# A change to a kernel

A Trainium2 kernel in raw Bass. Each change is traced through the code before it is run; then its result is given, and at the end why.

## The inputs

From the reference program:

~~~python
kernel_name = 'mk_sandwich_d1_jaxref_r4_17c95f'
~~~

The reference program's inputs, by name, type and shape:

~~~text
L0_attn_hidden_states: float32 [2, 2048, 256]
L0_attn_Wq: float32 [256, 256]
L0_attn_bq: float32 [256]
L0_attn_Wk: float32 [256, 256]
L0_attn_bk: float32 [256]
L0_attn_Wv: float32 [256, 256]
L0_attn_bv: float32 [256]
L0_attn_Wo: float32 [768, 256]
L0_attn_bo: float32 [256]
L0_attn_Wg: float32 [256, 3]
L0_attn_bg: float32 [3]
L0_attn_Wc: float32 [1024, 256]
L0_attn_bc: float32 [256]
L0_attn_Ws: float32 [256, 1]
L0_attn_bs: float32 [1]
L0_ffn_wqkv: float32 [2, 256, 1536]
L0_ffn_q_scale: float32 [2, 64]
L0_ffn_k_scale: float32 [2, 64]
L0_ffn_wo: float32 [2, 512, 256]
L0_ffn_ln_g: float32 [2, 256]
L0_ffn_ln_b: float32 [2, 256]
L0_ffn_w1: float32 [2, 256, 1364]
L0_ffn_b1: float32 [2, 1364]
L0_ffn_w2: float32 [2, 682, 256]
L0_ffn_b2: float32 [2, 256]
~~~

## The kernel

This version passes the check below. Parts that the changes do not touch are left out, as marked.

~~~python
from contextlib import ExitStack
import numpy as np
import concourse.bass as bass
from concourse import mybir
ALU = mybir.AluOpType
ACT = mybir.ActivationFunctionType
F32 = mybir.dt.float32
F32R = mybir.dt.float32r
AX_X = mybir.AxisListType.X
P = 128
B, N, D = 2, 2048, 256
DC = D // P
NB = B * N // P
BPB = N // P
GB = 4
NG = NB // GB
GPB = NG // B
GT = GB * P
RATIO, SEL, WIN = 4, 128, 64
# ... lines 20 to 25 stand in the diff
QK_SCALE = 8.0
HID = 682
FC = 6
FW = 114
BIG = 1e25
MARK = -3.4e38
# ... lines 32 to 35 left out
def hs_slot(t):
    return t + t // BPB
def build(nc, x0, Wq, bq, Wk, bk, Wv, bv, Wo, bo, Wg, bg, Wc, bc, Ws, bs,
          wqkv, q_scale, k_scale, wo, ln_g, ln_b, w1, b1, w2, b2, rope_base, out):
    with ExitStack() as ctx:
        base = [(nc.sbuf_base + 63) // 64 * 64]
        def place(name, shape, dt=F32):
            size = 4 * int(np.prod(shape[1:]))
            at = base[0]
            base[0] += (size + 31) // 32 * 32
            assert base[0] <= nc.sbuf_top, (name, base[0])
            return nc.alloc_sbuf_tensor_at(name, shape, dt, offset=at)
        def sem(name):
            return ctx.enter_context(nc.semaphore(name))
        x_sb = place("x_sb", [P, NB, D])
        hs_attn = place("hs_attn", [P, NB + B, P])
        hs_ffn = place("hs_ffn", [P, NB + B, P])
        ident = place("ident", [P, P])
# ... lines 54 to 56 left out
        neg_half = place("neg_half", [P, 16])
        warm = place("warm", [P, 1])
        raw = place("raw", [P, 3, 1536])
# ... lines 60 to 92 left out
        pT = place("pT", [P, 2, 4 * P])
        oT = place("oT", [P, INNER // P, P])
        base[0] = rope_at
# ... lines 96 to 99 left out
        base[0] = work_base
# ... lines 101 to 107 left out
        base[0] = wqkv_at
# ... lines 109 to 113 left out
        base[0] = stage0_base
        xnT = place("xnT", [P, DC, B * N])
        wq_sb = place("wq_sb", [P, DC, D])
        wk_sb = place("wk_sb", [P, DC, D])
        wv_sb = place("wv_sb", [P, DC, D])
        wc_sb = place("wc_sb", [P, RATIO * DC, D])
        wo3_sb = place("wo3_sb", [P, 3 * DC, D])
        wsg_sb = place("wsg_sb", [P, DC, 36])
        bsg_sb = place("bsg_sb", [P, 1])
        bqkc_sb = place("bqkc_sb", [P, 3, DC])
        bv_bc = place("bv_bc", [P, D])
        bo_bc = place("bo_bc", [P, D])
        rows = place("rows", [64, N])
        left = place("left", [64, N])
        place_row = place("place_row", [64, N])
        top8 = place("top8", [64, 8])
        iota1 = place("iota1", [P, P])
        turned = raw[:, 2, 0:BPB * 64].rearrange("p (c n) -> p c n", n=64)
# ... lines 132 to 137 stand in the diff
        x_in = place("x_in", [P, 2, GB, D])
        xn_st = place("xn_st", [P, GB, D])
# ... lines 140 to 161 stand in the diff
        kTc = place("kTc", [P, DC, NCOMP])
        vc = place("vc", [P, NCOMP // P, D])
        pc = place("pc", [P, NCOMP])
        pTc = place("pTc", [P, NCOMP // P, NCOMP])
# ... lines 166 to 171 stand in the diff
        phase_done = sem("phase_done")
        waited = sem("waited")
# ... lines 174 to 185 left out
            return type(n) is not int or 0 <= n - lag < NB
        def follows(b, n):
# ... lines 188 to 193 stand in the diff
            eng.drain().then_inc(phase_done, 1)
        def await_phase(eng, n):
# ... lines 196 to 200 left out
        w_loaded = sem("w_loaded")
# ... lines 202 to 204 left out
        l_stat_step = sem("l_stat_step")
        l_eps = sem("l_eps")
# ... lines 207 to 213 stand in the diff
        m_scaled = sem("m_scaled")
        m_norm = sem("m_norm")
        x1_made = sem("x1_made")
        x1_stats = sem("x1_stats")
        x1_aggr = sem("x1_aggr")
        x1_step = sem("x1_step")
        x1_root = sem("x1_root")
        x_made = sem("x_made")
# ... lines 222 to 226 left out
        x1_stored = sem("x1_stored")
        hs_moved = sem("hs_moved")
        row_t_ps = sem("row_t_ps")
# ... lines 230 to 251 stand in the diff
        pos_ps = sem("pos_ps")
        pos_ready = sem("pos_ready")
# ... lines 254 to 331 left out
        small_loaded = sem("small_loaded")
# ... lines 333 to 340 left out
        x0_b = x0.rearrange("b (t p) d -> (b t) p d", p=P)
        out_b = out.rearrange("b (t p) d -> (b t) p d", p=P)
        def group_of(dram, g):
            return dram[bass.ds(g * GB, GB), :, :].rearrange("t p d -> p t d")
        def col(v):
# ... lines 346 to 352 stand in the diff
        @block.sync
        def _(sp):
            def load_rope_operands(lay):
# ... lines 356 to 362 stand in the diff
                sp.sem_inc(started, 1)
            sp.wait_ge(rows_zero, 2)
# ... lines 365 to 369 left out
            for w_sb, w in ((wq_sb, Wq), (wk_sb, Wk), (wv_sb, Wv)):
                sp.dma_start(w_sb[:], w.rearrange("(c p) n -> p c n", p=P)).then_inc(w_loaded, 16)
            sp.dma_start(wo3_sb[:], Wo.rearrange("(c p) n -> p c n", p=P)).then_inc(w_loaded, 16)
# ... lines 373 to 378 stand in the diff
                for i in range(2):
                    sp.wait_ge(l_norm, u * (2 * GB) + (i + 1) * GB)
                    sp.dma_start(x_in[:, i], group_of(x0_b, u * 2 + 2 + i)).then_inc(x_loaded[i], 16)
            sp.dma_start(raw[:, 0:2], wqkv[0].rearrange("(c p) n -> p c n", p=P)).then_inc(raw_attn, 16)
            end_phase(sp, 1)
# ... lines 384 to 409 stand in the diff
            for lay in range(DEPTH):
                end_phase(sp, 4 + 4 * lay)
                sp.dma_start(wo_sb[:], wo[lay].rearrange("(c p) n -> p c n", p=P)).then_inc(wo_loaded, 16)
                sp.dma_start(ln_gb[:, 0], col(ln_g[lay])).then_inc(wo_loaded, 16)
                sp.dma_start(ln_gb[:, 1], col(ln_b[lay])).then_inc(wo_loaded, 16)
# ... lines 415 to 417 left out
                sp.dma_start(b2_sb[:], b2[lay].rearrange("(o n) -> o n", o=1).broadcast_to([P, D])).then_inc(wo_loaded, 16)
                sp.dma_start(raw[:, 0:2, 0:2 * HID], w1[lay].rearrange("(c p) n -> p c n", p=P)).then_inc(raw_ffn, 16)
                raw_w2 = raw[:, 2, :].rearrange("p (c n) -> p c n", n=D)
# ... lines 421 to 469 left out
        def _(pool):
# ... lines 471 to 502 left out
            def inverse_root(var, out_ap, eps, ready, n_ready, stepped, n_step, done, width):
                pool.wait_ge(ready, n_ready)
                settle(pool)
                pool.tensor_scalar(out_ap, var, eps, None, ALU.add).then_inc(stepped, 1)
                pool.wait_ge(stepped, n_step)
                settle(pool)
                pool.tensor_tensor(out_ap, out_ap, neg_half[:, 0:width], ALU.pow).then_inc(done, 1)
            with pool.Fori(0, NG // 2) as u:
                for i in range(2):
                    g = u * 2 + i
                    inverse_root(l_mv[:, i, :, 1], l_rstd[:, i], 1e-5, l_stats, (g + 1) * GB, l_eps, g + 1, l_rs, GB)
            end_phase(pool, 1)
            for b in range(B):
                pool.wait_ge(sel_used, (b + 1) * BPB)
# ... lines 517 to 551 stand in the diff
                settle(pool)
                pool.tensor_scalar(sc_x[:, 0, 0], qk_sc[:, 0], -QK_SCALE, None, ALU.mult).then_inc(sc_made, 1)
                pool.tensor_copy(sc_x[:, 0, 1], qk_sc[:, 1]).then_inc(sc_made, 1)
                for i, s in ((0, QK_SCALE), (1, -1.0)):
# ... lines 556 to 562 stand in the diff
                end_phase(pool, 4 + 4 * lay)
                k0 = lay * NB
                def stage_h(b):
# ... lines 566 to 569 left out
                    pool.tensor_copy(h_in[:, 0], x_sb[:, b, 0:P]).then_inc(h_staged, 1)
                    pool.tensor_copy(h_in[:, 1], hs_attn[:, b + b // BPB, :]).then_inc(h_staged, 1)
# ... lines 572 to 677 left out
        def _(act):
            act.wait_ge(consts_ready, 1)
            act.activation(warm[:], warm[:], ACT.Exp).then_inc(gate_exp, 1)
            for b in range(B):
                with act.Fori(0, GPB) as gg:
                    g = gg + b * GPB
                    for c in range(DC):
                        act.wait_ge(xnT_ps, 1 + 2 * g + c + 1)
                        settle(act)
                        act.activation(xnT[:, c, bass.ds(g * GT, GT)], bank[:, c], ACT.Copy).then_inc(xnT_ready, 1)
# ... lines 688 to 691 left out
                    act.activation(rows[32 * b:32 * b + 4, bass.ds(gg * GT, GT)], bank[32 * b:32 * b + 4, 2],
                                   ACT.Identity, bias=bsg_sb[32 * b:32 * b + 4, :]).then_inc(rows_ready, 1)
            end_phase(act, 1)
            act.wait_ge(row_t_ready, 1)
# ... lines 696 to 701 stand in the diff
                    if T == NCOMP:
                        act.activation(tokT[:, m, 0:T], bank[:, m, 0:T], ACT.Identity, bias=bqkc_sb[:, 2, m:m + 1]).then_inc(tok_ready, 1)
                    else:
                        act.activation(tokT[:, m, 0:T], bank[:, m, 0:T], ACT.Copy).then_inc(tok_ready, 1)
                for i, dst in enumerate((qTc, kTc)):
                    for m in range(DC):
                        act.wait_ge(com_qk_ps, 4 * job + 2 * i + m + 1)
                        act.activation(dst[:, m, 0:T], bank[:, 2 + 2 * i + m, 0:T], ACT.Identity, bias=bqkc_sb[:, i, m:m + 1]).then_inc(com_qk, 1)
                for qb in range(T // P):
                    act.wait_ge(com_nm, n0 + qb + 1)
                    act.activation(pc[:, 0:T], bank[:, 6, 0:T], ACT.Exp, bias=c_max[:, 1:2], scale=SCALE, accum_out=c_max[:, 2:3]).then_inc(com_e, 1)
                    act.wait_ge(com_pt_ps, n0 + qb + 1)
                    act.activation(pTc[:, 0:T // P, qb * P:(qb + 1) * P], bank[:, 7, 0:T].rearrange("p (k q) -> p k q", q=P), ACT.Copy).then_inc(com_pt, 1)
# ... lines 715 to 756 stand in the diff
                act.activation(wqkv_hi[:, c], raw[:, c], ACT.Copy).then_inc(split_hi, 1)
            for lay in range(DEPTH):
                act.wait_ge(x_made, NB)
                act.activation(kT[:, :, 1], zero[:, 0:1, None].broadcast_to([P, HEADS // 2, P]), ACT.Copy).then_inc(kv_zero, 1)
                act.activation(v_sb[:, 1], zero[:].broadcast_to([P, INNER]), ACT.Copy).then_inc(kv_zero, 1)
# ... lines 762 to 969 left out
        def _(pe):
            pe.wait_ge(consts_ready, 1)
            pe.wait_ge(w_small, 16 * 8)
            for b in range(B):
                with pe.Fori(0, GPB) as gg:
                    g = gg + b * GPB
                    pe.wait_ge(l_norm, (g + 1) * GB)
                    for c in range(DC):
                        if c == 0:
                            pe.wait_ge(xnT_ready, 1 + 2 * g)
                        for i in range(GB):
                            tr = pe.transpose(bank[:, c, i * P:(i + 1) * P], xn_st[:, i, c * P:(c + 1) * P], ident[:])
                        tr.then_inc(xnT_ps, 1)
                    pe.wait_ge(xnT_ready, 1 + 2 * g + 2)
                    pe.wait_ge(rows_ready, 1 + g)
                    for c in range(DC):
                        mm = pe.matmul(bank[0:36, 2], wsg_sb[:, c], xnT[:, c, bass.ds(g * GT, GT)],
                                       start=(c == 0), stop=(c == DC - 1))
                    mm.then_inc(rows_ps, 1)
            end_phase(pe, 1)
            for c in range(BPB):
# ... lines 991 to 996 stand in the diff
                    for m in range(DC):
                        for c in range(DC):
                            mm = pe.matmul(bank[:, 2 + 2 * i + m, 0:T], w_sb[:, c, m * P:(m + 1) * P], tokT[:, c, 0:T], start=(c == 0), stop=(c == DC - 1))
                        mm.then_inc(com_qk_ps, 1)
                for kb in range(T // P):
                    for c in range(DC):
                        mm = pe.matmul(bank[:, kb // 2, (kb % 2) * D:(kb % 2 + 1) * D], tokT[:, c, kb * P:(kb + 1) * P], wv_sb[:, c],
                                       start=(c == 0), stop=(c == DC - 1))
                mm.then_inc(com_v_ps, 1)
                pe.wait_ge(com_qk, 4 * (job + 1))
                for qb in range(T // P):
                    n = n0 + qb
                    pe.wait_ge(com_e, n)
                    for c in range(DC):
                        mm = pe.matmul(bank[:, 6, 0:T], qTc[:, c, qb * P:(qb + 1) * P], kTc[:, c, 0:T], start=(c == 0), stop=(c == DC - 1))
# ... lines 1012 to 1014 left out
                    for kb in range(T // P):
                        tr = pe.transpose(bank[:, 7, kb * P:(kb + 1) * P], pc[:, kb * P:(kb + 1) * P], ident[:])
# ... lines 1017 to 1023 left out
            for job, (T, b, at, n0) in enumerate(JOBS):
# ... lines 1025 to 1035 left out
                else:
                    if b == 0:
# ... lines 1038 to 1040 left out
                        for c in range(BPB):
                            tr = pe.transpose(bank[:, 6 + c // 8, (c % 8) * 64:(c % 8) * 64 + 64], place_row[:, c * P:(c + 1) * P], ident[0:64, 0:64])
                        tr.then_inc(pos_ps, 1)
                    for c in range(BPB):
                        n = b * BPB + c
                        pe.wait_ge(sel_made, n + 1)
                        for m in range(DC):
                            mm = pe.matmul(bank[:, m, 0:P], x_sb[:, n, m * P:(m + 1) * P], sel_m[:, n % 2], start=(c == 0), stop=(c == BPB - 1))
# ... lines 1049 to 1052 left out
                attend(job, T, at, n0)
            pe.wait_ge(com_c, len(JOBS))
            for n in range(B * (NCOMP // P)):
                b, qb = divmod(n, NCOMP // P)
                if n:
                    pe.wait_ge(com_add, n)
                terms = [(cT[:, m, n * P:(n + 1) * P], m) for m in range(DC)]
                if qb == 0:
                    at = B * NCOMP + b * P
                    terms += [(cT[:, m, at:at + P], DC + m) for m in range(DC)]
                for i, (c_ap, row) in enumerate(terms):
                    mm = pe.matmul(bank[:, 6, 0:D], c_ap, wo3_sb[:, row], start=(i == 0), stop=(i == len(terms) - 1))
# ... lines 1065 to 1113 stand in the diff
                k0 = lay * NB
                def transposes(b):
# ... lines 1116 to 1411 left out
        def _(dve):
# ... lines 1413 to 1466 left out
            for job, (T, b, at, n0) in enumerate(JOBS):
# ... lines 1468 to 1493 left out
                for qb in range(T // P):
# ... lines 1495 to 1501 left out
                    dve.tensor_scalar(c_max[:, 1:2], c_max[:, 0:1], -SCALE, None, ALU.mult).then_inc(com_nm, 1)
                    dve.wait_ge(com_e, n + 1)
                    dve.reciprocal(c_max[:, 3:4], c_max[:, 2:3]).then_inc(com_f, 1)
                    dve.wait_ge(com_f, 2 * n + 1)
                    which = 0 if T == NCOMP else 1
                    dve.tensor_tensor(c_max[:, 3:4], c_max[:, 3:4], gate[:, qb, b, which:which + 1], ALU.mult).then_inc(com_f, 1)
                    dve.wait_ge(com_f, 2 * n + 2)
                    dve.tensor_scalar(pc[:, 0:T], pc[:, 0:T], c_max[:, 3:4], None, ALU.mult).then_inc(com_p, 1)
            for n in range(B * (NCOMP // P)):
                b, qb = divmod(n, NCOMP // P)
                dve.wait_ge(com_o, n + 1)
                dve.wait_ge(bo_added, b + 1)
                dve.tensor_tensor(x_sb[:, b * BPB + qb], bank[:, 6, 0:D], x_sb[:, b * BPB + qb], ALU.add).then_inc(com_add, 1)
# ... lines 1515 to 1599 stand in the diff
                dve.wait_ge(split_hi, c + 1)
                dve.tensor_tensor(wqkv_lo[:, c], raw[:, c], wqkv_hi[:, c], ALU.subtract)
            for lay in range(DEPTH):
                dve.wait_ge(sc_made, 18 + 6 * (lay + 1))
                cs = raw[:, 2, 0:BPB * 64].rearrange("p (t k d) -> p t k d", t=BPB, k=2)
                for i in range(2):
# ... lines 1606 to 1612 stand in the diff
                k0 = lay * NB
                def lo(b):
# ... lines 1615 to 1622 left out
                    dve.tensor_tensor(hT_lo[:], bank[:, 3, 0:2 * P].rearrange("p (c t) -> p c t", c=DC), hT_hi[:], ALU.subtract).then_inc(hT_lo_ready, 1)
# ... lines 1624 to 1940 left out
    base = (half + 0.4 * DH).astype(np.float64) / (1.4 * DH)
    scale = base[None, :] ** (((t - N // 2) / 64.0).astype(np.float64))[:, None]
# ... lines 1943 to 1955 left out
    args.append(nc.dram_tensor("rope_base", arrays["rope_base"].shape, F32, kind="ExternalInput").ap())
# ... lines 1957 to 1960 left out
~~~

## The check

Each version is built for the chip and then run in the instruction-level simulator with its race detector on. The run must end, and the outputs must be finite and agree with the reference within bounds. A version can fail by a data race, a semaphore race, a deadlock, NaN or inf, wrong values, a read of memory that it has not written, or a refusal by the build. The simulator fills memory that was never written with NaN and refuses most reads of bytes that still belong to an earlier tile.

## Change 1, to the kernel above

~~~diff
--- before.py
+++ after.py
@@ -20,6 +20,8 @@
 NCOMP = N // RATIO
 SCALE = 0.25
 WK = WIN + WIN // 2
+UT = 4 * WIN + WIN // 2
+LATE = 2
 ROUNDS = SEL // 8
 DEPTH, HEADS, DH = 2, 8, 64
 INNER = HEADS * DH
@@ -132,6 +134,9 @@
         gate = place("gate", [P, BPB, B, 3])
         gsum = place("gsum", [P, BPB, B])
         mask_win = place("mask_win", [P, WK])
+        wp_sb = place("wp_sb", [P, DC, D])
+        bp_bc = raw[:, 2, BPB * 64:BPB * 64 + D]
+        bv_col = place("bv_col", [P, DC])
         after_const = base[0]
         base[0] = max(after_const, work_base)
         after_const = base[0]
@@ -140,22 +145,25 @@
         l_bst = place("l_bst", [P, 2, GB, 6])
         l_mv = place("l_mv", [P, 2, GB, 2])
         l_rstd = place("l_rstd", [P, 2, GB])
-        x0_in = x_in[:].rearrange("p a b d -> p (a b) d")
-        m_bst = place("m_bst", [P, 6])
-        m_mv = place("m_mv", [P, 2])
-        m_t = place("m_t", [P, 6])
-        m_scale = place("m_scale", [P, 1])
-        f_bst1 = place("f_bst1", [P, 6])
-        f_mv1 = place("f_mv1", [P, 2])
-        f_r = place("f_r", [P, 1])
-        xw = place("xw", [P, DC, WK])
-        qTw = place("qTw", [P, DC, 2, WIN])
-        kTw = place("kTw", [P, DC, WK])
-        vw = place("vw", [P, D])
-        pw = place("pw", [P, WK])
-        w_max = place("w_max", [P, 4])
-        pTw = place("pTw", [P, P])
-        cTw = place("cTw", [P, DC, P])
+        base[0] = after_const
+        x0_in = place("x0_in", [P, 4, GB, D])
+        hs_st = hs_ffn[:, 9:17, :].rearrange("p (a b) d -> p a b d", a=2)
+        xs_st = place("xs_st", [P, GB, D])
+        m_bst = place("m_bst", [P, 2, 6])
+        m_mv = place("m_mv", [P, 2, GB, 2])
+        m_t = place("m_t", [P, 2, GB])
+        m_scale = place("m_scale", [P, 2, GB])
+        m_shift = place("m_shift", [P, 2, GB])
+        f_bst1 = place("f_bst1", [P, 2, 6])
+        f_mv1 = place("f_mv1", [P, 2, GB, 2])
+        f_r = place("f_r", [P, 2, GB])
+        f_shift = place("f_shift", [P, 2, GB])
+        qTw = place("qTw", [P, 2, DC, 4, 2, WIN])
+        kTw = place("kTw", [P, 2, DC, UT])
+        vw = place("vw", [P, 2, D])
+        pw = place("pw", [P, 2, WK])
+        w_max = place("w_max", [P, 4, 4])
+        pTw = place("pTw", [P, 2, P])
         base[0] = after_const
         tokT = place("tokT", [P, DC, NCOMP])
         qTc = place("qTc", [P, DC, NCOMP])
@@ -166,6 +174,8 @@
         c_max = place("c_max", [P, 4])
         sel_m = place("sel_m", [P, 2, P])
         cT = place("cT", [P, DC, B * NCOMP + B * P])
+        wvT = cT[:, 0, 0:DC * D].rearrange("p (c m) -> p c m", c=DC)
+        bv_rep = cT[:, 1, 0:DC * P].rearrange("p (c m) -> p c m", c=DC)
         bank = ctx.enter_context(nc.psum_tensor("bank", [P, 8, 512], F32))
         x1_dram = nc.dram_tensor("x1_scratch", [NB, P, D], F32, kind="Internal").ap()
         consts_ready = sem("consts_ready")
@@ -188,6 +198,8 @@
             return type(b) is not int or b >= n
         def later(b, n):
             return min(b + n, NB - 1) if type(b) is int else b + n
+        def sin_operand(lay):
+            return pT[:] if lay else hs_ffn[:, 1:9, :].rearrange("p (a s) n -> p a (s n)", a=2)
         def settle(eng):
             eng.sem_inc(waited, 1)
         def arrive(eng):
@@ -207,7 +219,7 @@
         l_rs = sem("l_rs")
         l_norm = sem("l_norm")
         l_copied = sem("l_copied")
-        x0_loaded = sem("x0_loaded")
+        x0_loaded = [sem(f"x0_loaded{i}") for i in range(4)]
         m_stats = sem("m_stats")
         m_aggr = sem("m_aggr")
         m_step = sem("m_step")
@@ -230,22 +242,19 @@
         row_t_ready = sem("row_t_ready")
         gate_step = sem("gate_step")
         gate_exp = sem("gate_exp")
-        win_x = sem("win_x")
-        win_q_ps = sem("win_q_ps")
-        win_k_ps = sem("win_k_ps")
+        wp_ps = sem("wp_ps")
+        wp_ready = sem("wp_ready")
+        win_qk_ps = sem("win_qk_ps")
+        win_qk = sem("win_qk")
         win_v_ps = sem("win_v_ps")
-        win_q = sem("win_q")
-        win_k = sem("win_k")
         win_v = sem("win_v")
         win_s = sem("win_s")
         win_m = sem("win_m")
         win_e = sem("win_e")
         win_f = sem("win_f")
-        win_p = sem("win_p")
+        shift_made = sem("shift_made")
         win_pt_ps = sem("win_pt_ps")
         win_pt = sem("win_pt")
-        win_c_ps = sem("win_c_ps")
-        win_c = sem("win_c")
         win_o = sem("win_o")
         win_add = sem("win_add")
         topk_step = sem("topk_step")
@@ -346,7 +355,7 @@
             return v.rearrange("(c p) -> p c", p=P)
         def row_bc(v):
             return v.rearrange("(o n) -> o n", o=1).broadcast_to([P, v.shape[0]])
-        NLOAD = 10
+        NLOAD = 11
         JOBS = [(NCOMP, 0, 0, 0), (NCOMP, 1, NCOMP, 4), (P, 0, B * NCOMP, 8), (P, 1, B * NCOMP + P, 9)]
         ctx.enter_context(nc.allow_non_contiguous_dma(reason="biases and scales, a few hundred elements"))
         block = ctx.enter_context(nc.Block())
@@ -356,7 +365,7 @@
                 sp.dma_start(qk_sc[:, 0], q_scale[lay].rearrange("(o n) -> o n", o=1).broadcast_to([P, DH])).then_inc(small_loaded, 16)
                 sp.dma_start(qk_sc[:, 1], k_scale[lay].rearrange("(o n) -> o n", o=1).broadcast_to([P, DH])).then_inc(small_loaded, 16)
                 sp.dma_start(raw[:, 2, 0:BPB * 64], rope_base[:, 0]).then_inc(small_loaded, 16)
-                sp.dma_start(pT[:].rearrange("p a n -> p (a n)"), rope_base[:, 1]).then_inc(small_loaded, 16)
+                sp.dma_start(sin_operand(lay).rearrange("p a n -> p (a n)"), rope_base[:, 1]).then_inc(small_loaded, 16)
             for g in range(2):
                 sp.dma_start(x_in[:, g], group_of(x0_b, g)).then_inc(x_loaded[g], 16)
             for started in (l_copied, v_ready, win_add, x_attn, x_ffn, xnT_ps, xnT_ready, rows_ready, nT_ps, nT_lo, *out_stored):
@@ -373,6 +382,7 @@
             sp.dma_start(wc_sb[:], Wc.rearrange("(c p) n -> p c n", p=P)).then_inc(w_loaded, 16)
             for i, v in enumerate((bq, bk, bc)):
                 sp.dma_start(bqkc_sb[:, i], col(v)).then_inc(w_loaded, 16)
+            sp.dma_start(bv_col[:], col(bv)).then_inc(w_loaded, 16)
             sp.dma_start(bv_bc[:], row_bc(bv)).then_inc(w_loaded, 16)
             sp.dma_start(bo_bc[:], row_bc(bo)).then_inc(w_loaded, 16)
             with sp.Fori(0, NG // 2 - 1) as u:
@@ -384,26 +394,27 @@
             end_phase(sp, 2)
             arrive(sp)
             load_rope_operands(0)
-            sp.dma_start(x_in[:, 0], group_of(x0_b, 0)).then_inc(x0_loaded, 16)
-            sp.wait_ge(x0_loaded, 16)
-            sp.dma_start(x_in[:, 1], group_of(x0_b, 1)).then_inc(x0_loaded, 16)
-            def move_group(g, i):
-                sp.wait_ge(x_made, (g + 1) * GB)
-                sp.dma_start(hs_attn[1:P, bass.ds(g * GB + g // GPB, GB), :],
-                             x_sb[0:P - 1, bass.ds(g * GB, GB), P:D]).then_inc(hs_moved, 16)
-                sp.dma_start(hs_attn[0:1, bass.ds(g * GB + g // GPB + 1, GB), :],
-                             x_sb[P - 1:P, bass.ds(g * GB, GB), P:D]).then_inc(hs_moved, 16)
-                sp.dma_start(group_of(x1_dram, g), x_in[:, i]).then_inc(x1_stored, 16)
-            with sp.Fori(0, NG // 2 - 1) as u:
-                for i in range(2):
-                    g = u * 2 + i
-                    move_group(g, i)
-                    sp.wait_ge(x1_stored, 16 * (g + 1))
-                    sp.wait_ge(x0_loaded, 16 * (g + 2))
-                    sp.dma_start(x_in[:, i], group_of(x0_b, g + 2)).then_inc(x0_loaded, 16)
-            move_group(NG - 2, 0)
-            sp.wait_ge(x1_stored, 16 * (NG - 1))
-            move_group(NG - 1, 1)
+            for g in range(4):
+                sp.dma_start(x0_in[:, g], group_of(x0_b, g)).then_inc(x0_loaded[g], 16)
+            def store_x1(g):
+                sp.wait_ge(x1_made, g + 1)
+                sp.dma_start(group_of(x1_dram, g), x0_in[:, g % 4]).then_inc(x1_stored, 16)
+            def move_group(g):
+                sp.wait_ge(shift_made, g + 1)
+                at = g * GB + g // GPB
+                sp.dma_start(hs_attn[1:P, at:at + GB, :], hs_st[0:P - 1, g % 2]).then_inc(hs_moved, 16)
+                sp.dma_start(hs_attn[0:1, at + 1:at + 1 + GB, :], hs_st[P - 1:P, g % 2]).then_inc(hs_moved, 16)
+            def next_x0(g):
+                sp.wait_ge(x_made, (g - 3) * GB)
+                sp.wait_ge(x1_stored, 16 * (g - 1))
+                sp.dma_start(x0_in[:, g % 4], group_of(x0_b, g)).then_inc(x0_loaded[g % 4], 16)
+            for g in range(NG + 2):
+                if g < NG:
+                    store_x1(g)
+                if g >= 2:
+                    if g + 2 < NG:
+                        next_x0(g + 2)
+                    move_group(g - 2)
             sp.wait_ge(x1_stored, 16 * NG)
             sp.wait_ge(hs_moved, 32 * NG)
             await_phase(sp, 3)
@@ -517,35 +528,50 @@
                 pool.tensor_tensor(x_sb[:, b * BPB:(b + 1) * BPB, :], x_sb[:, b * BPB:(b + 1) * BPB, :],
                                    bo_bc[:, None, :].broadcast_to([P, BPB, D]), ALU.add).then_inc(bo_added, 1)
             end_phase(pool, 2)
-            def double_norm_scale(b):
-                pool.wait_ge(m_aggr, b + 1)
-                settle(pool)
-                var = m_mv[:, 1:2]
-                pool.tensor_scalar(m_t[:, 0:1], var, 0.25, 1e-6, ALU.mult, ALU.add).then_inc(m_step, 1)
-                pool.tensor_scalar(m_t[:, 1:2], var, 0.25, None, ALU.mult).then_inc(m_step, 1)
-                pool.wait_ge(m_step, 7 * b + 2)
-                pool.tensor_tensor(m_t[:, 0:1], m_t[:, 0:1], neg_half[:, 0:1], ALU.pow).then_inc(m_step, 1)
-                pool.wait_ge(m_step, 7 * b + 3)
-                pool.tensor_tensor(m_t[:, 2:3], m_t[:, 1:2], m_t[:, 0:1], ALU.mult).then_inc(m_step, 1)
-                pool.wait_ge(m_step, 7 * b + 4)
-                pool.tensor_tensor(m_t[:, 3:4], m_t[:, 2:3], m_t[:, 0:1], ALU.mult).then_inc(m_step, 1)
-                pool.wait_ge(m_step, 7 * b + 5)
-                settle(pool)
-                pool.tensor_scalar(m_t[:, 4:5], m_t[:, 3:4], 1e-5, 4.0, ALU.add, ALU.mult).then_inc(m_step, 1)
-                pool.wait_ge(m_step, 7 * b + 6)
-                pool.tensor_tensor(m_t[:, 5:6], m_t[:, 4:5], neg_half[:, 0:1], ALU.pow).then_inc(m_step, 1)
-                pool.wait_ge(m_step, 7 * b + 7)
-                pool.tensor_tensor(m_scale[:], m_t[:, 5:6], m_t[:, 0:1], ALU.mult).then_inc(m_scaled, 1)
-            def x1_norm_root(b):
-                inverse_root(f_mv1[:, 1:2], f_r[:], 1e-5, x1_aggr, b + 1, x1_step, b + 1, x1_root, 1)
-            double_norm_scale(0)
-            double_norm_scale(1)
-            with pool.Fori(0, NB - 2) as b:
-                x1_norm_root(b)
-                double_norm_scale(b + 2)
+            def sum_scales(g):
+                i = g % 2
+                pool.wait_ge(m_aggr, GB * (g + 1))
+                if g >= 2:
+                    pool.wait_ge(m_norm, GB * (g - 1))
+                var = m_mv[:, i, :, 1]
+                pool.tensor_scalar(m_t[:, 0], var, 1.0 + 1e-5, 4e-11, ALU.mult, ALU.add).then_inc(m_step, 1)
+                pool.wait_ge(m_step, 3 * g + 1)
+                pool.tensor_tensor(m_scale[:, i], m_t[:, 0], neg_half[:, 0:GB], ALU.pow).then_inc(m_step, 1)
+                pool.wait_ge(m_step, 3 * g + 2)
+                pool.tensor_tensor(m_t[:, 1], m_mv[:, i, :, 0], m_scale[:, i], ALU.mult).then_inc(m_step, 1)
+                pool.wait_ge(m_step, 3 * g + 3)
+                pool.tensor_scalar(m_shift[:, i], m_t[:, 1], -1.0, None, ALU.mult).then_inc(m_scaled, 1)
+            def make_x1(g):
+                pool.wait_ge(m_norm, GB * (g + 1))
+                pool.wait_ge(x0_loaded[g % 4], 16 * (g // 4 + 1))
+                pool.tensor_tensor(x0_in[:, g % 4], x0_in[:, g % 4], xs_st[:], ALU.add).then_inc(x1_made, 1)
+            def x1_scales(g):
+                i = g % 2
+                pool.wait_ge(x1_aggr, GB * (g + 1))
+                if g >= 2:
+                    pool.wait_ge(x_made, GB * (g - 1))
+                pool.tensor_scalar(f_r[:, i], f_mv1[:, i, :, 1], 1e-5, None, ALU.add).then_inc(x1_step, 1)
+                pool.wait_ge(x1_step, 3 * g + 1)
+                pool.tensor_tensor(f_r[:, i], f_r[:, i], neg_half[:, 0:GB], ALU.pow).then_inc(x1_step, 1)
+                pool.wait_ge(x1_step, 3 * g + 2)
+                pool.tensor_tensor(f_shift[:, i], f_mv1[:, i, :, 0], f_r[:, i], ALU.mult).then_inc(x1_step, 1)
+                pool.wait_ge(x1_step, 3 * g + 3)
+                pool.tensor_scalar(f_shift[:, i], f_shift[:, i], -1.0, None, ALU.mult).then_inc(x1_root, 1)
+            def shifted(g):
+                pool.wait_ge(x_made, GB * (g + 1))
+                if g >= 2:
+                    pool.wait_ge(hs_moved, 32 * (g - 1))
+                pool.tensor_copy(hs_st[:, g % 2], x_sb[:, g * GB:(g + 1) * GB, P:D]).then_inc(shift_made, 1)
+            for G in range(1, NG + 5):
+                if 0 <= G - 2 < NG - LATE:
+                    make_x1(G - 2)
+                if G - 1 < NG:
+                    sum_scales(G - 1)
+                if 0 <= G - 3 < NG:
+                    x1_scales(G - 3)
+                if 0 <= G - 4 < NG:
+                    shifted(G - 4)
             arrive(pool)
-            x1_norm_root(NB - 2)
-            x1_norm_root(NB - 1)
             await_phase(pool, 3)
             for lay in range(DEPTH):
                 pool.wait_ge(small_loaded, 64 * (lay + 1))
@@ -556,7 +582,7 @@
                     pool.tensor_scalar(sc_x[:, 1, i, 0:32], qk_sc[:, i, 32:64], s, None, ALU.mult).then_inc(sc_made, 1)
                     pool.tensor_scalar(sc_x[:, 1, i, 32:64], qk_sc[:, i, 0:32], -s, None, ALU.mult).then_inc(sc_made, 1)
                 pool.wait_ge(sc_made, 18 + 6 * (lay + 1))
-                sn = pT[:].rearrange("p a (t k d) -> p (a t) k d", k=2, d=32)
+                sn = sin_operand(lay).rearrange("p a (t k d) -> p (a t) k d", k=2, d=32)
                 for i, h in ((0, 0), (0, 1), (1, 0)):
                     pool.tensor_tensor(rope[:, :, 1, i, 32 * h:32 * h + 32], sn[:, :, i, :],
                                        sc_x[:, 1, i, 32 * h:32 * h + 32][:, None, :].broadcast_to([P, BPB, 32]), ALU.mult)
@@ -696,6 +722,12 @@
             act.activation(gate[:, :, 0], turned[:, :, 1:4], ACT.Exp, scale=-1.0).then_inc(gate_exp, 1)
             act.activation(gate[:, :, 1], turned[:, :, 33:36], ACT.Exp, scale=-1.0).then_inc(gate_exp, 1)
             act.wait_ge(w_loaded, 16 * NLOAD)
+            act.activation(bv_rep[:], bv_col[:, :, None].broadcast_to([P, DC, P]), ACT.Copy).then_inc(wp_ready, 1)
+            act.wait_ge(wp_ps, 1)
+            act.activation(wvT[:], bank[:, 2].rearrange("p (c m) -> p c m", c=DC), ACT.Copy).then_inc(wp_ready, 1)
+            act.wait_ge(wp_ps, 2)
+            act.activation(wp_sb[:], bank[:, 3].rearrange("p (c n) -> p c n", c=DC), ACT.Copy).then_inc(wp_ready, 1)
+            act.activation(bp_bc[:], bank[:, 4, 0:D], ACT.Copy).then_inc(wp_ready, 1)
             for job, (T, b, at, n0) in enumerate(JOBS):
                 act.wait_ge(tok_ps, job + 1)
                 for m in range(DC):
@@ -715,42 +747,59 @@
                 act.wait_ge(com_c_ps, job + 1)
                 act.activation(cT[:, :, at:at + T], bank[:, 0:2, 0:T], ACT.Copy).then_inc(com_c, 1)
             end_phase(act, 2)
-            def token(j):
-                return (j % NB) // BPB * N + (j % BPB) * WIN
-            def win_front(j):
-                if type(j) is not int or j:
-                    act.wait_ge(win_v_ps, j)
-                settle(act)
-                act.activation(xw[:], xnT[:, :, bass.ds(token(j), WK)], ACT.Copy).then_inc(win_x, 1)
-            def win_qk(j):
-                act.wait_ge(win_q_ps, j + 1)
-                if type(j) is not int or j:
-                    act.wait_ge(win_s, j)
-                for m in range(DC):
-                    for w in range(2):
-                        act.activation(qTw[:, m, w, :], bank[:, 0, m * WK + w * WIN // 2:m * WK + w * WIN // 2 + WIN],
-                                       ACT.Identity, bias=bqkc_sb[:, 0, m:m + 1]).then_inc(win_q, 1)
-                act.wait_ge(win_k_ps, j + 1)
-                for m in range(DC):
-                    act.activation(kTw[:, m], bank[:, 1, m * WK:(m + 1) * WK],
-                                   ACT.Identity, bias=bqkc_sb[:, 1, m:m + 1]).then_inc(win_k, 1)
+            def unit_out(k):
+                h, u = divmod(k, 4)
+                m = u % DC
+                act.wait_ge(win_qk_ps, k + 1)
+                if h >= 2:
+                    act.wait_ge(win_s, 4 * (h - 1))
+                if u < DC:
+                    act.activation(qTw[:, h % 2, m, :, 0, :], bank[:, k % 2, 0:4 * WIN].rearrange("p (j t) -> p j t", t=WIN),
+                                   ACT.Identity, bias=bqkc_sb[:, 0, m:m + 1])
+                    act.activation(qTw[:, h % 2, m, :, 1, :], bank[:, k % 2, WIN // 2:UT].rearrange("p (j t) -> p j t", t=WIN),
+                                   ACT.Identity, bias=bqkc_sb[:, 0, m:m + 1]).then_inc(win_qk, 1)
+                else:
+                    act.activation(kTw[:, h % 2, m], bank[:, k % 2, 0:UT], ACT.Identity, bias=bqkc_sb[:, 1, m:m + 1]).then_inc(win_qk, 1)
             def win_exp(j):
                 act.wait_ge(win_m, j + 1)
-                act.activation(pw[:], pw[:], ACT.Exp, bias=w_max[:, 0:1], scale=-1.0,
-                               accum_out=w_max[:, 2:3]).then_inc(win_e, 1)
-            win_qk(0)
-            win_front(0)
+                act.activation(pw[:, j % 2], pw[:, j % 2], ACT.Exp, bias=w_max[:, j % 4, 0:1], scale=-1.0,
+                               accum_out=w_max[:, j % 4, 2:3]).then_inc(win_e, 1)
+            def win_turned(j):
+                act.wait_ge(win_pt_ps, j + 1)
+                if j >= 2:
+                    act.wait_ge(win_o, j - 1)
+                act.activation(pTw[0:WK, j % 2], bank[0:WK, 4, 0:P], ACT.Copy).then_inc(win_pt, 1)
+            def norm_sum(b):
+                g, r = divmod(b, GB)
+                act.wait_ge(m_scaled, g + 1)
+                if g:
+                    act.wait_ge(x1_made, g)
+                act.activation(xs_st[:, r], x_sb[:, b, :], ACT.Identity, bias=m_shift[:, g % 2, r:r + 1],
+                               scale=m_scale[:, g % 2, r:r + 1]).then_inc(m_norm, 1)
+            def norm_x1(b):
+                g, r = divmod(b, GB)
+                act.wait_ge(x1_root, g + 1)
+                act.activation(x_sb[:, b, :], x0_in[:, g % 4, r], ACT.Identity, bias=f_shift[:, g % 2, r:r + 1],
+                               scale=f_r[:, g % 2, r:r + 1]).then_inc(x_made, 1)
+            for k in range(5):
+                unit_out(k)
             win_exp(0)
-            win_qk(1)
-            win_front(1)
-            with act.Fori(0, NB) as j:
-                act.wait_ge(win_pt_ps, j + 1)
-                act.activation(pTw[0:WK, :], bank[0:WK, 4, 0:P], ACT.Copy).then_inc(win_pt, 1)
-                act.wait_ge(win_c_ps, j + 1)
-                act.activation(cTw[:], bank[:, 5, 0:2 * P].rearrange("p (m q) -> p m q", m=DC), ACT.Copy).then_inc(win_c, 1)
-                win_exp(j + 1)
-                win_front(j + 2)
-                win_qk(j + 2)
+            for n in range(NB + 18):
+                g, r = divmod(n, GB)
+                if n + 1 < NB:
+                    win_exp(n + 1)
+                if n < NB:
+                    win_turned(n)
+                if n + 5 < NB:
+                    unit_out(n + 5)
+                if r >= 2 and 0 <= n - 6 < NB:
+                    b = (n - 6) // GB * GB + 2 * (r - 2)
+                    norm_sum(b)
+                    norm_sum(b + 1)
+                if r < 2 and 0 <= n - 16 < NB:
+                    b = (n - 16) // GB * GB + 2 * r
+                    norm_x1(b)
+                    norm_x1(b + 1)
             end_phase(act, 3)
             act.wait_ge(raw_attn, 16)
             for c in range(DC):
@@ -991,6 +1040,18 @@
                 tr = pe.transpose(bank[:, 6 + c // 8, (c % 8) * 64:(c % 8) * 64 + 64], rows[:, c * P:(c + 1) * P], ident[0:64, 0:64])
             tr.then_inc(row_t_ps, 1)
             pe.wait_ge(w_loaded, 16 * NLOAD)
+            for c in range(DC):
+                for m in range(DC):
+                    tr = pe.transpose(bank[:, 2, (c * DC + m) * P:(c * DC + m + 1) * P], wv_sb[:, m, c * P:(c + 1) * P], ident[:])
+            tr.then_inc(wp_ps, 1)
+            pe.wait_ge(wp_ready, 2)
+            for m in range(DC):
+                for c in range(DC):
+                    pe.matmul(bank[:, 3, m * D:(m + 1) * D], wvT[:, c, m * P:(m + 1) * P], wo3_sb[:, 2 * DC + c], start=(c == 0), stop=(c == DC - 1))
+            for c in range(DC):
+                mm = pe.matmul(bank[:, 4, 0:D], bv_rep[:, c], wo3_sb[:, 2 * DC + c], start=(c == 0), stop=(c == DC - 1))
+            mm.then_inc(wp_ps, 1)
+            pe.wait_ge(wp_ready, 4)
             def attend(job, T, at, n0):
                 pe.wait_ge(tok_ready, 2 * (job + 1))
                 for i, w_sb in enumerate((wq_sb, wk_sb)):
@@ -1065,49 +1126,56 @@
                 mm.then_inc(com_o, 1)
             end_phase(pe, 2)
             def token(j):
-                return (j % NB) // BPB * N + (j % BPB) * WIN
-            def win_qk(j):
-                for i, w_sb in enumerate((wq_sb, wk_sb)):
-                    for m in range(DC):
-                        for c in range(DC):
-                            mm = pe.matmul(bank[:, i, m * WK:(m + 1) * WK], w_sb[:, c, m * P:(m + 1) * P], xnT[:, c, bass.ds(token(j), WK)],
-                                           start=(c == 0), stop=(c == DC - 1))
-                    mm.then_inc((win_q_ps, win_k_ps)[i], 1)
-            def win_values(j, c):
-                if c == 0:
-                    pe.wait_ge(win_x, j + 1)
-                    if type(j) is not int or j:
-                        pe.wait_ge(win_v, j)
-                mm = pe.matmul(bank[0:WK, 2, 0:D], xw[:, c], wv_sb[:, c], start=(c == 0), stop=(c == DC - 1))
-                if c == DC - 1:
-                    mm.then_inc(win_v_ps, 1)
+                return j // BPB * N + j % BPB * WIN
+            def unit(k):
+                h, u = divmod(k, 4)
+                m = u % DC
+                w_sb = (wq_sb, wk_sb)[u // DC]
+                if k >= 2:
+                    pe.wait_ge(win_qk, k - 1)
+                for c in range(DC):
+                    mm = pe.matmul(bank[:, k % 2, 0:UT], w_sb[:, c, m * P:(m + 1) * P], xnT[:, c, token(4 * h):token(4 * h) + UT],
+                                   start=(c == 0), stop=(c == DC - 1))
+                mm.then_inc(win_qk_ps, 1)
+            def win_values(j):
+                if j >= 2:
+                    pe.wait_ge(win_v, j - 1)
+                for c in range(DC):
+                    mm = pe.matmul(bank[0:WK, 2 + j % 2, 0:D], xnT[:, c, token(j):token(j) + WK], wp_sb[:, c], start=(c == 0), stop=(c == DC - 1))
+                mm.then_inc(win_v_ps, 1)
             def win_scores(j):
-                pe.wait_ge(win_q, 4 * j + 4)
-                pe.wait_ge(win_k, 2 * j + 2)
+                pe.wait_ge(win_qk, 4 * (j // 4) + 4)
+                if j:
+                    pe.wait_ge(win_m, j)
+                i, s = j // 4 % 2, j % 4
                 for m in range(DC):
-                    mm = pe.matmul(bank[:, 3, 0:WK], qTw[:, m].rearrange("p a b -> p (a b)"), kTw[:, m], start=(m == 0), stop=(m == DC - 1))
+                    mm = pe.matmul(bank[:, 5, 0:WK], qTw[:, i, m, s].rearrange("p a b -> p (a b)"), kTw[:, i, m, s * WIN:s * WIN + WK],
+                                   start=(m == 0), stop=(m == DC - 1))
                 mm.then_inc(win_s, 1)
-            win_qk(0)
-            win_values(0, 0)
-            win_values(0, 1)
+            def win_turn(j):
+                pe.wait_ge(win_e, j + 1)
+                if j:
+                    pe.wait_ge(win_pt, j)
+                pe.transpose(bank[0:WK, 4, 0:P], pw[:, j % 2], ident[:]).then_inc(win_pt_ps, 1)
+            def win_out(j):
+                pe.wait_ge(win_pt, j + 1)
+                pe.wait_ge(win_v, j + 1)
+                if j >= 2:
+                    pe.wait_ge(win_add, 1 + j - 1)
+                pe.matmul(bank[:, 6 + j % 2, 0:D], pTw[0:WK, j % 2], vw[0:WK, j % 2], start=True, stop=True).then_inc(win_o, 1)
+            for k in range(5):
+                unit(k)
+            win_values(0)
             win_scores(0)
-            win_qk(1)
-            with pe.Fori(0, NB) as j:
-                pe.wait_ge(win_p, j + 1)
-                pe.transpose(bank[0:WK, 4, 0:P], pw[:], ident[:]).then_inc(win_pt_ps, 1)
-                win_values(j + 1, 0)
-                pe.wait_ge(win_pt, j + 1)
-                for m in range(DC):
-                    mm = pe.matmul(bank[:, 5, m * P:(m + 1) * P], vw[0:WK, m * P:(m + 1) * P], pTw[0:WK, :], start=True, stop=True)
-                mm.then_inc(win_c_ps, 1)
-                win_values(j + 1, 1)
-                win_scores(j + 1)
-                win_qk(j + 2)
-                pe.wait_ge(win_c, j + 1)
-                pe.wait_ge(win_add, 1 + j)
-                for m in range(DC):
-                    mm = pe.matmul(bank[:, 6, 0:D], cTw[:, m], wo3_sb[:, 2 * DC + m], start=(m == 0), stop=(m == DC - 1))
-                mm.then_inc(win_o, 1)
+            for n in range(NB):
+                if n + 1 < NB:
+                    win_scores(n + 1)
+                if n + 5 < NB:
+                    unit(n + 5)
+                win_turn(n)
+                if n + 1 < NB:
+                    win_values(n + 1)
+                win_out(n)
             end_phase(pe, 3)
             for lay in range(DEPTH):
                 end_phase(pe, 4 + 4 * lay)
@@ -1515,85 +1583,68 @@
             end_phase(dve, 2)
             def win_values(j):
                 dve.wait_ge(win_v_ps, j + 1)
-                if type(j) is not int or j:
-                    dve.wait_ge(win_c_ps, j)
-                dve.tensor_tensor(vw[0:WK, :], bank[0:WK, 2, 0:D], bv_bc[0:WK, :], ALU.add).then_inc(win_v, 1)
+                if j >= 2:
+                    dve.wait_ge(win_o, j - 1)
+                dve.tensor_tensor(vw[0:WK, j % 2], bank[0:WK, 2 + j % 2, 0:D], bp_bc[0:WK, :], ALU.add).then_inc(win_v, 1)
             def win_hide(j):
                 dve.wait_ge(win_s, j + 1)
-                if type(j) is not int or j:
-                    dve.wait_ge(win_pt_ps, j)
-                settle(dve)
-                dve.tensor_tensor_reduce(pw[:], bank[:, 3, 0:WK], mask_win[:], -SCALE, 3e38, ALU.add, ALU.min, w_max[:, 0:1]).then_inc(win_m, 1)
+                if j >= 2:
+                    dve.wait_ge(win_pt_ps, j - 1)
+                dve.tensor_tensor_reduce(pw[:, j % 2], bank[:, 5, 0:WK], mask_win[:], -SCALE, 3e38, ALU.add, ALU.min, w_max[:, j % 4, 0:1]).then_inc(win_m, 1)
             def win_inverse(j):
                 dve.wait_ge(win_e, j + 1)
-                dve.reciprocal(w_max[:, 3:4], w_max[:, 2:3]).then_inc(win_f, 1)
-            def win_weigh(j):
-                dve.wait_ge(win_f, j + 1)
-                dve.tensor_scalar(pw[:], pw[:], w_max[:, 3:4], gate[:, j % BPB, (j % NB) // BPB, 2:3], ALU.mult, ALU.mult).then_inc(win_p, 1)
+                dve.reciprocal(w_max[:, j % 4, 3:4], w_max[:, j % 4, 2:3]).then_inc(win_f, 1)
+            def win_gate(j):
+                dve.wait_ge(win_f, 2 * j + 1)
+                dve.tensor_tensor(w_max[:, j % 4, 1:2], w_max[:, j % 4, 3:4], gate[:, j % BPB, j // BPB, 2:3], ALU.mult).then_inc(win_f, 1)
             def win_add_up(j):
                 dve.wait_ge(win_o, j + 1)
-                dve.tensor_tensor(x_sb[:, j, :], bank[:, 6, 0:D], x_sb[:, j, :], ALU.add).then_inc(win_add, 1)
+                dve.wait_ge(win_f, 2 * j + 2)
+                dve.scalar_tensor_tensor(x_sb[:, j, :], bank[:, 6 + j % 2, 0:D], w_max[:, j % 4, 1:2], x_sb[:, j, :], ALU.mult, ALU.add).then_inc(win_add, 1)
             def sum_stats(b):
                 dve.wait_ge(win_add, 1 + b + 1)
-                settle(dve)
-                dve.bn_stats(m_bst[:], x_sb[:, b, :]).then_inc(m_stats, 1)
+                dve.bn_stats(m_bst[:, b % 2], x_sb[:, b, :]).then_inc(m_stats, 1)
             def sum_moments(b):
                 dve.wait_ge(m_stats, b + 1)
-                settle(dve)
-                dve.bn_aggr(m_mv[:], m_bst[:]).then_inc(m_aggr, 1)
-            def norm_sum(b):
-                dve.wait_ge(m_scaled, b + 1)
-                dve.tensor_scalar(xn_st[:, 0], x_sb[:, b, :], m_mv[:, 0:1], m_scale[:], ALU.subtract, ALU.mult).then_inc(m_norm, 1)
-            def make_x1(b):
-                dve.wait_ge(m_norm, b + 1)
-                dve.wait_ge(x0_loaded, 16 * (b // GB + 1))
-                dve.tensor_tensor(x0_in[:, b % (2 * GB), :], x0_in[:, b % (2 * GB), :], xn_st[:, 0], ALU.add).then_inc(x1_made, 1)
+                if b >= 2 * GB:
+                    dve.wait_ge(m_scaled, b // GB - 1)
+                dve.bn_aggr(m_mv[:, b // GB % 2, b % GB], m_bst[:, b % 2]).then_inc(m_aggr, 1)
+            def make_x1(g):
+                dve.wait_ge(m_norm, GB * (g + 1))
+                dve.wait_ge(x0_loaded[g % 4], 16 * (g // 4 + 1))
+                dve.tensor_tensor(x0_in[:, g % 4], x0_in[:, g % 4], xs_st[:], ALU.add).then_inc(x1_made, 1)
             def x1_moments(b):
-                dve.wait_ge(x1_made, b + 1)
-                settle(dve)
-                dve.bn_stats(f_bst1[:], x0_in[:, b % (2 * GB), :]).then_inc(x1_stats, 1)
+                dve.wait_ge(x1_made, b // GB + 1)
+                dve.bn_stats(f_bst1[:, b % 2], x0_in[:, b // GB % 4, b % GB]).then_inc(x1_stats, 1)
             def x1_aggregate(b):
                 dve.wait_ge(x1_stats, b + 1)
-                settle(dve)
-                dve.bn_aggr(f_mv1[:], f_bst1[:]).then_inc(x1_aggr, 1)
-            def norm_x1(b):
-                dve.wait_ge(x1_root, b + 1)
-                dve.tensor_scalar(x_sb[:, b, :], x0_in[:, b % (2 * GB), :], f_mv1[:, 0:1], f_r[:], ALU.subtract, ALU.mult).then_inc(x_made, 1)
-            def window_step(j, before):
-                win_values(j + 1)
-                win_hide(j + 1)
-                if before >= 2:
-                    x1_moments(j - 2)
-                win_inverse(j + 1)
-                if before >= 2:
-                    x1_aggregate(j - 2)
-                win_weigh(j + 1)
-                win_add_up(j)
-                if before >= 1:
-                    norm_sum(j - 1)
-                sum_stats(j)
-                if before >= 1:
-                    make_x1(j - 1)
-                sum_moments(j)
-                if before >= 2:
-                    norm_x1(j - 2)
+                if b >= 2 * GB:
+                    dve.wait_ge(x1_root, b // GB - 1)
+                dve.bn_aggr(f_mv1[:, b // GB % 2, b % GB], f_bst1[:, b % 2]).then_inc(x1_aggr, 1)
             win_values(0)
             win_hide(0)
-            win_inverse(0)
-            win_weigh(0)
-            window_step(0, 0)
-            window_step(1, 1)
-            with dve.Fori(2, NB) as j:
-                window_step(j, 2)
+            for n in range(NB + 18):
+                if n + 1 < NB:
+                    win_hide(n + 1)
+                if n % GB == 0 and NG - LATE <= n // GB - 2 < NG:
+                    make_x1(n // GB - 2)
+                if 1 <= n <= NB:
+                    win_add_up(n - 1)
+                if n < NB:
+                    win_inverse(n)
+                if 9 <= n < NB + 9:
+                    x1_moments(n - 9)
+                if 1 <= n <= NB:
+                    sum_stats(n - 1)
+                if n < NB:
+                    win_gate(n)
+                if n + 1 < NB:
+                    win_values(n + 1)
+                if 9 <= n < NB + 9:
+                    x1_aggregate(n - 9)
+                if 1 <= n <= NB:
+                    sum_moments(n - 1)
             arrive(dve)
-            x1_moments(NB - 2)
-            x1_aggregate(NB - 2)
-            norm_sum(NB - 1)
-            make_x1(NB - 1)
-            norm_x1(NB - 2)
-            x1_moments(NB - 1)
-            x1_aggregate(NB - 1)
-            norm_x1(NB - 1)
             dve.wait_ge(x_made, NB)
             await_phase(dve, 3)
             for c in range(DC):
@@ -1606,7 +1657,7 @@
                     for h in range(2):
                         dve.tensor_tensor(rope[:, :, 0, i, 32 * h:32 * h + 32], cs[:, :, i, :],
                                           sc_x[:, 0, i, 32 * h:32 * h + 32][:, None, :].broadcast_to([P, BPB, 32]), ALU.mult)
-                sn = pT[:].rearrange("p a (t k d) -> p (a t) k d", k=2, d=32)
+                sn = sin_operand(lay).rearrange("p a (t k d) -> p (a t) k d", k=2, d=32)
                 dve.tensor_tensor(rope[:, :, 1, 1, 32:64], sn[:, :, 1, :],
                                   sc_x[:, 1, 1, 32:64][:, None, :].broadcast_to([P, BPB, 32]), ALU.mult)
                 end_phase(dve, 4 + 4 * lay)
~~~

### Trace

1. Hunks in order.
   - Constants `UT = 288` and `LATE = 2`.
   - New SBUF: `wp_sb`, `bp_bc` (in `raw[:, 2, 1024:1280]`), `bv_col`, `x0_in` (four groups), `xs_st`, and doubled statistics, `qTw`, `kTw`, `vw`, `pw`, `pTw`. `hs_st` lies on `hs_ffn` slots 9-16, `wvT`/`bv_rep` on `cT`, and the layer 0 sine operand on `hs_ffn` slots 1-8.
   - Semaphores: `x0_loaded` becomes four; `wp_*`, `win_qk*` and `shift_made` appear; eight window ones go. `NLOAD` is 11.
   - SP: stores, moves and x0 loads reordered over `range(NG + 2)`.
   - Pool: group scales, `make_x1`, `shifted`.
   - ACT: folded weights, `unit_out`, both normalisations.
   - PE: folded weights, units of four windows, banks 0-7.
   - DVE: the window loop, unrolled with delays.

2. Do the loads add up? wq, wk, wv, wo3, wc, three biases, `bv_col`, `bv_bc` and `bo_bc` make 11. This equals `NLOAD`.

3. Is the folded weight right? The transposes put block (c, m) at column `(c * DC + m) * P` of bank 2, which `wvT[:, c, m*P:...]` reads. The bank 3 product is then Wv times the third part of Wo, and bank 4 holds bv times it in every row. PE waits `wp_ready` 2 before using both operands. ACT copies banks 3 and 4 at `wp_ps` 2, and PE waits `wp_ready` 4 before `attend`. `cT` is written by the jobs only after that. The two groups of bank 3 run one after the other, so a later start clears only bits of a finished group. Sound.

4. Do the algebra changes hold? The old scale reduces to 1/sqrt(v + 4e-5*(0.25v + 1e-6)), which is `var * (1 + 1e-5) + 4e-11` to the power -0.5. Deferring gate and row sum to `scalar_tensor_tensor` is the same product, since the bias is inside the weighted sum. Its one PSUM tensor input and SBUF scalar are legal for VectorE.

5. Window shapes: `token(4 * h) + UT` reaches at most 768 + 288 = 1056 within a batch of 2048. `WIN // 2:UT` is 256 columns, four windows of 64. The keys of s = 3 end at 192 + 96 = 288. Within bounds.

6. Window slots and banks. Unit k waits `win_qk` k-1, so bank k % 2 has been emptied of unit k-2. Values wait `win_v` j-1, scores wait `win_m` j, the transpose waits `win_pt` j. Output j waits `win_add` j, which with the starting 1 means add j-2 is done. `qTw` half h % 2 waits `win_s` 4(h-1). For k = 8 that is score 3, issued in PE trip 2, while ACT needs it in trip 3. No cycle.

7. Could the four-engine pipeline lock? In terms of Pool's G: `make_x1(G-2)` needs ACT trip 4G-1, `sum_scales(G-1)` needs DVE trip 4G, `x1_scales(G-3)` needs DVE trip 4G, `shifted(G-4)` needs ACT trip 4G+1. DVE trip 4G+1 needs `x1_made` G-1, which is Pool G's first item. At G = 4: ACT 15, DVE 16, ACT 17, with DVE 17 fed by `x1_made` 3. The tail: DVE trip 32 makes group 6 after `m_norm` 28 (ACT trip 31), and trip 36 makes group 7 after ACT trip 35, whose `m_scaled` 8 needs only DVE trip 32. No lock.

8. `x1_made` now has two incrementing engines. DVE's seventh follows `m_norm` 28, and ACT's `norm_sum(24)` waits `x1_made` 6, so Pool's six precede it. Ordered.

9. x0 slots: `next_x0(g)` waits `x_made` (g-3)*GB and `x1_stored` 16*(g-1). Called as `next_x0(s + 2)` in trip s, it waits 16*(s+1), exactly the s+1 stores issued so far, so no store beyond the count can help. `x0_loaded` has a semaphore per slot, and a slot's next load follows consumption of its last. Clean.

10. `m_t[:, 1]` is rewritten in `sum_scales(7)` with no `make_x1(6)` in between on Pool. The rewrite waits `m_step` 23, raised by a Pool instruction after the read in group 6, on the same partitions and cores. In order.

11. `hs_moved` is waited on mid-stream for the first time. `shifted(g)` has `pool.wait_ge(hs_moved, 32 * (g - 1))`, meant as "moves 0 to g-2 have landed", before it overwrites `hs_st[:, g % 2]`. Which moves can be in flight there? SP issues `move_group(g - 1)` once `shift_made` reaches g, which `shifted(g - 1)` supplies before Pool reaches `shifted(g)`.

12. By hand for g = 2: Pool waits 32.
   - SP trip 2 issues move 0 (two DMAs, 16 each).
   - Trip 3 waits `x1_made` 4, `x_made` 8, `x1_stored` 64 and `shift_made` 2, then issues move 1 on the same semaphore. None of these waits concerns `hs_moved`, and Pool's items between `shifted(1)` and `shifted(2)` do not either.
   - So 64 increments may have been issued against a wait of 32. As counts, move 1's can meet it in place of move 0's.

   Could one queue's order close this? The Trainium skill's DMA page says completion is not FIFO per issuing engine, and that two DMAs in flight sharing a semaphore can pass such a wait early. The 127-partition half uses one engine, so 15 of its 16 are posted at once.

13. The same count fault holds for g = 3 to 7: move g-1 is issued without a wait on `hs_moved` for move g-2. The code before the change waited on `hs_moved` only for the full 32 * NG, where partial sums cannot matter, and it serialised `x0_loaded` with `sp.wait_ge(x0_loaded, 16 * (g + 2))` before the next load. That serialising wait has no counterpart for the moves.

14. `hs_st` and the layer 0 sine operand occupy slots 9-16 and 1-8, leaving boundary slots 0 and 17 alone. Overlap of `x0_in` with buffers written just after phase 3 depends on left-out placements and is not judged.

15. Weighing: the algebra, window banks and progress hold. The one fault found is the `hs_moved` wait, which increments of a later move can meet; the overwrite of `hs_st` under an unfinished move is its consequence. The forecast is a semaphore race, reported at the wait before any data race.

Verdict before the run: it fails with a semaphore race (chance of passing: 22 in 100).

### Result

The version failed with a semaphore race.

~~~text
SemaphoreRace: Pool (I-833) waits for semaphore $134 hs_moved >= 32, which can be met by SP (I-256) (incremented it to 16), SP (I-257) (incremented it to 32) and also by SP (I-264) (incremented it to 48), SP (I-265) (incremented it to 64): on hardware the wait may pass after either.
~~~

## Trying a fix

Step 12 found it. Pool's I-833 is `shifted(2)` waiting for 32; I-256 and I-257 are move 0, I-264 and I-265 move 1. `move_group` must wait for `32 * g` before issuing move g, which also covers step 13's cases.

~~~diff
--- before.py
+++ after.py
@@ -402,4 +402,6 @@
             def move_group(g):
                 sp.wait_ge(shift_made, g + 1)
+                if g:
+                    sp.wait_ge(hs_moved, 32 * g)
                 at = g * GB + g // GPB
                 sp.dma_start(hs_attn[1:P, at:at + GB, :], hs_st[0:P - 1, g % 2]).then_inc(hs_moved, 16)
~~~

Each move's increments now follow the full count of all earlier moves, so none can fill Pool's wait for `32 * (g - 1)`. The new waits depend only on DMAs already issued, so they add no cycle, and no space or semaphore is added. The final `32 * NG` stays right. The risk is a second fault hidden behind the first, likeliest in the overlays whose placements are left out. Chance of passing: 77 in 100.

The patched version passed the check.

The run confirms that the race is gone and that the check finds nothing behind it; the patched version was not run on a chip. The cause's "`move_group` must wait" is too strong: one semaphore per slot of `hs_st` would also serve. The patch cures the fault but adds more order than needed. Moves no longer overlap each other, and SP's later stores and x0 loads queue behind the new wait.

## Why change 1 failed

An increment that a wait did not count is safe when it is ordered after the wait, or after the increments that the wait counted. Move g-1 was ordered after neither. The rule behind the early pass is on the DMA page that step 12 cites.

Before the change the moves read `x_sb` directly. They had no staging slot to reuse, and the only printed wait on `hs_moved` was for the whole total.

A chip could be harmed: Pool may overwrite `hs_st[:, 1]` in `shifted(5)` while move 3 still reads it, leaving wrong rows in `hs_attn` (not run).

The trace in hindsight. The forecast was right. Step 12 decided it, and step 11 had picked out the wait. The pass of the patched version bears out for the checker what steps 7 to 10 found on progress, `x1_made`, the x0 slots and `m_t`, since the patch only adds a wait and leaves the other lines as they were. Step 14 left the placement of `x0_in` open because of left-out lines; the patched version keeps it, and the check raised no complaint.

To carry over. When a change adds a mid-stream wait on a semaphore shared by several DMAs, or adds a DMA that increments such a semaphore, count every increment that can be issued before the wait passes. If that exceeds the awaited value, wait for the whole issued total, hold back the later DMA until the earlier count is full, or use a semaphore per slot.
